# A change to a kernel

A Trainium2 kernel in Tile for eight cores. Each change is traced through the code before it is run; then its result is given, and at the end why.

## The inputs

From the reference program:

~~~python
kernel_name = 'mk_adaln_d1_jaxref_r4_3e8f2e'
~~~

The reference program's inputs, by name, type and shape, before any split over the cores:

~~~text
L0_attn_x: bfloat16 [4, 512, 512]
L0_attn_Wxproj: bfloat16 [257, 512]
L0_attn_Winproj: bfloat16 [128, 512]
L0_attn_Woutproj: bfloat16 [512, 128]
L0_attn_conv_w: bfloat16 [512, 1, 4]
L0_attn_conv_b: bfloat16 [512]
L0_attn_A_log: bfloat16 [128]
L0_attn_D: bfloat16 [512]
L0_ffn_w_router: bfloat16 [2, 512]
L0_ffn_w_fc: bfloat16 [2, 2048, 512]
L0_ffn_w_proj: bfloat16 [2, 512, 2048]
L0_c: bfloat16 [4, 512]
L0_wmod: bfloat16 [512, 3072]
~~~

## The kernel

This version passes the check below.

~~~python
import numpy as np
import concourse.bass as bass
import concourse.tile as tile
from concourse import mybir
from concourse.kernels.custom_comms.mesh import tile_mesh_alltoall_device
from concourse.libnrt import PhysicalAddress, get_dma_mask_from_physical
F32 = mybir.dt.float32
BF16 = mybir.dt.bfloat16
F16 = mybir.dt.float16
I32 = mybir.dt.int32
AF = mybir.ActivationFunctionType
ALU = mybir.AluOpType
ET = mybir.EngineType
L, D, S, H = 512, 512, 128, 2048
T = 256
DT = D // 128
HT = H // 128
BLK = 32
NS = 256 + BLK
XB = 128 - BLK
EPS = 1e-5
HM_SCALE = 1.0 / 64
PIECES = ((0, 1, 0, 256), (1, 2, 0, 256), (0, 1, 256, 512), (1, 2, 256, 512))
def input_shard_spec():
    b = ("core_a", "core_b")
    return {"L0_attn_x": (b, None, None), "L0_wmod": (None, b + ("hbm",))}
def kernel(tc, ins, outs):
    nc = tc.nc
    out = outs[0]
    g = lambda n: ins["L0_" + n]
    x, cvec, wmod = g("attn_x"), g("c"), g("wmod")
    Wx, Win, Wout = g("attn_Wxproj"), g("attn_Winproj"), g("attn_Woutproj")
    conv_w, conv_b, A_log, Dv = g("attn_conv_w"), g("attn_conv_b"), g("attn_A_log"), g("attn_D")
    w_r, w_fc, w_pj = g("ffn_w_router"), g("ffn_w_fc"), g("ffn_w_proj")
    V, A, G, P, SP = nc.vector, nc.scalar, nc.gpsimd, nc.tensor, nc.sync
    with (
        tc.sbuf_pool(name="sb", bufs=1) as sb,
        tc.sbuf_pool(name="wk", bufs=3) as wk,
        tc.psum_pool(name="ps", bufs=8) as ps,
    ):
        def psum(shape, dt=F32, name="ps"):
            return ps.tile(shape, dt, tag="bank", name=name)
        def st(shape, dt, name):
            return sb.tile(shape, dt, name=name)
        res = [st([128, j1 - j0, hi - lo], BF16, f"res{i}") for i, (j0, j1, lo, hi) in enumerate(PIECES)]
        every = [st([128, 8, j1 - j0, hi - lo], BF16, f"every{i}") for i, (j0, j1, lo, hi) in enumerate(PIECES)]
        with tc.manual_schedule(), nc.allow_non_contiguous_dma(reason="tiny vectors"):
            A.preload_act_table_set("natural_log_exp_and_others")
            ct = st([16, 128], BF16, "ct")
            SP.dma_start(out=ct[:], in_=cvec.rearrange("b (k p) -> (b k) p", p=128))
            cw = st([128, DT, 4], BF16, "cw")
            G.dma_start(out=cw[:], in_=conv_w[:, 0, :].rearrange("(k p) t -> p k t", p=128))
            wsh = st([128, DT, 384], BF16, "wsh")
            A.dma_start(out=wsh[:], in_=wmod.rearrange("(k p) n -> p k n", p=128))
            pid = SP.partition_id()
            half = pid % 2
            xq = st([3, D], BF16, "xq")
            SP.dma_start(out=xq[:], in_=x[0][bass.ds(half * (T - 3), 3), :])
            xo = st([128, 2, D], BF16, "xo")
            SP.dma_start(out=xo[:], in_=x[0].rearrange("(n p) d -> p n d", p=128)[:, bass.ds(half * 2, 2), :])
            winn = st([128, D], BF16, "winn")
            SP.dma_start(out=winn[:], in_=Win[:, :])
            wo = st([128, DT, S], BF16, "wo")
            SP.dma_start(out=wo[:], in_=Wout.rearrange("(k p) s -> p k s", p=128))
            rows = [st([n, 128], BF16, f"rows{n}") for n in (12, 9)]
            ROWS = ((0, 0, 4, Wx[2 * S].rearrange("(k p) -> k p", p=128)),
                    (0, 4, 12, w_r.rearrange("e (k p) -> (e k) p", p=128)),
                    (1, 0, 4, conv_b.rearrange("(k p) -> k p", p=128)),
                    (1, 4, 8, Dv.rearrange("(k p) -> k p", p=128)),
                    (1, 8, 9, A_log.rearrange("(o p) -> o p", o=1)))
            vecs = [st([128, n], F32, f"vecs{n}") for n in (12, 9)]
            wd, wrc = vecs[0][:, 0:4], vecs[0][:, 4:12].rearrange("p (e k) -> p e k", e=2)
            cbf, dv, al = vecs[1][:, 0:4], vecs[1][:, 4:8], vecs[1][:, 8:9]
            def row_load(i):
                t, lo, hi, src = ROWS[i]
                SP.dma_start(out=rows[t][lo:hi, :], in_=src)
            def to_vecs(t):
                n = rows[t].shape[0]
                pt = psum([128, 12], BF16, "pvec")
                P.transpose(pt[:, 0:n], rows[t][:], idb[0:n, 0:n])
                return lambda: V.tensor_copy(vecs[t][:], pt[:, 0:n])
            row_load(0)
            row_load(1)
            wfn = st([128, 4, D], BF16, "wfn")
            SP.dma_start(out=wfn[:], in_=w_fc[0, 0:512, :].rearrange("(n p) d -> p n d", p=128))
            tb = np.zeros((8, 128, 9), np.float32)
            for r in range(8):
                tb[r, :, 8] = r % 2
                if r % 2 == 0:
                    tb[r, :, r + 1] = 1
            tbl = nc.inline_tensor(tb)
            who = st([128, 1, 9], F32, "who")
            SP.dma_start(out=who[:], in_=tbl[bass.ds(pid, 1), :, :].rearrange("a p o -> p a o"))
            flag = who[:, 0, 8:9]
            for i in range(2, 5):
                row_load(i)
            wfT = st([128, 2, DT, H], BF16, "wfT")
            wpT = [st([128, 2, HT, 256], BF16, f"wpT{c}") for c in range(2)]
            wxT = st([128, DT, 2 * S], BF16, "wxT")
            winT = st([128, DT, S], BF16, "winT")
            def wf_load(e, lo, hi):
                SP.dma_start_transpose(out=wfT[:, e, :, lo:hi], in_=w_fc[e, lo:hi, :])
            def wpc(e, ht, lo, hi):
                return wpT[lo // 256][:, e, ht, lo % 256:(hi - 1) % 256 + 1]
            def wp_load(e, lo, hi):
                SP.dma_start_transpose(out=wpT[lo // 256][:, e, :, lo % 256:(hi - 1) % 256 + 1], in_=w_pj[e, lo:hi, :])
            silu_e = st([16, 128], F32, "silu_e")
            A.activation(silu_e[:], ct[:], AF.Exp, scale=-1.0)
            A.activation(silu_e[:], silu_e[:], AF.Ln, bias=1.0)
            A.activation(silu_e[:], silu_e[:], AF.Exp, scale=-1.0)
            warm = st([128, 512], BF16, "warm")
            V.memset(warm[:], 0.25)
            iota = st([128, 2, NS], F16, "iota")
            for j in range(2):
                for c0, c1, s0 in ((0, 128, 0), (128, 256, 128 + BLK), (256, NS, 128)):
                    G.iota(iota[:, j, c0:c1], pattern=[[1, c1 - c0]], base=s0 - 128 * j,
                           channel_multiplier=-1, allow_small_or_imprecise_dtypes=True)
            tok = st([128, 2], F32, "tok")
            G.iota(tok[:], pattern=[[128, 2]], base=0, channel_multiplier=1, allow_small_or_imprecise_dtypes=True)
            nst = st([128, 2], F32, "nst")
            G.iota(nst[:], pattern=[[-128, 2]], base=NS, channel_multiplier=-1, allow_small_or_imprecise_dtypes=True)
            ones_h = st([128, 128], F16, "ones_h")
            G.memset(ones_h[:], 1.0)
            eps_t = st([128, 1], F32, "eps_t")
            G.memset(eps_t[:], EPS)
            ones_f = st([128, 128], F32, "ones_f")
            G.memset(ones_f[:], 1.0)
            mones = st([128, 128], F16, "mones")
            G.memset(mones[:], -1.0)
            zero = st([128, T], F32, "zero")
            G.memset(zero[:], 0.0)
            perm = st([128, 2, 384], BF16, "perm")
            G.memset(perm[:, :, NS:], 0.0)
            yt = [st([128, 2, 128], BF16, f"yt{c}") for c in range(2)]
            for c in range(2):
                G.memset(yt[c][:, :, BLK:], 0.0)
            R = st([128, DT, 4], F16, "R")
            G.memset(R[:, :, 2], 1.0)
            G.memset(R[:, :, 3], 0.0)
            id16 = st([128, 128], F16, "id16")
            V.tensor_scalar(id16[:], iota[:, 0, 0:128], 0.0, None, ALU.is_equal)
            idb = st([128, 128], BF16, "idb")
            V.tensor_copy(idb[:], id16[:])
            po = [psum([128, D], F32, f"po{j}") for j in range(2)]
            small = psum([128, 32], F32, "small")
            warm_b = psum([128, 512], F32, "warm_b")
            def warmup(n, pt=warm_b):
                for i in range(n):
                    P.matmul(pt[:], warm[:, 0:128], warm[:], start=True, stop=True, skip_group_check=True)
            warmup(7)
            sc = st([128, 4, DT], F16, "sc")
            scr = st([16, 128], F16, "scr")
            msend = st([128, 8, 3], F32, "msend")
            mod = st([128, 8, 3], F32, "mod")
            modc = mod[:].rearrange("p r m -> p (r m)")
            sa_, ca_, ga_, sb_, cb_, gb_ = [modc[:, 4 * i:4 * i + 4] for i in range(6)]
            dk = [st([128, 4, 128], F16, f"dk{d}") for d in range(DT)]
            def taps(d, eng=V, ks=range(4)):
                for k in ks:
                    eng.tensor_scalar(dk[d][:, k, :], id16[:], cwf[:, d, k:k + 1], None, ALU.mult)
            cwf = st([128, DT, 4], F32, "cwf")
            A.copy(cwf[:], cw[:])
            def taps_a(d, ks):
                for k in ks:
                    A.activation(dk[d][:, k, :], id16[:], AF.Copy, scale=cwf[:, d, k:k + 1])
            taps_a(0, range(4))
            taps_a(2, (0, 1))
            tri = st([128, 2, 128], F16, "tri")
            trc = st([128, 128], F16, "trc")
            V.tensor_scalar(trc[:], iota[:, 0, 0:128], 0.0, -1.0, ALU.is_ge, ALU.mult)
            def tri_j(j):
                V.tensor_scalar(tri[:, j, :], id16[:], nst[:, j:j + 1], None, ALU.mult)
                V.tensor_add(tri[:, j, :], tri[:, j, :], trc[:])
            tri_j(0)
            V.tensor_mul(scr[:], silu_e[:], ct[:])
            pt16 = psum([128, 16], F16, "tpc")
            P.transpose(pt16[:], scr[:], id16[0:16, 0:16])
            tri_j(1)
            st6 = st([128, 3, 6], F32, "st6")
            mvq = st([3, 2], F32, "mvq")
            V.bn_stats(st6[0:3, 2, :], xq[:])
            V.tensor_copy(sc[:].rearrange("p b k -> p (b k)"), pt16[:])
            V.bn_aggr(mvq[:], st6[0:3, 2, :])
            warmup(1)
            pm = psum([128, 3, 4], F32, "pm")
            for m in range(3):
                for k in range(DT):
                    P.matmul(pm[:, m, :], wsh[:, k, m * 128:(m + 1) * 128], sc[:, :, k], start=k == 0, stop=k == DT - 1)
            xT = st([128, DT, T], BF16, "xT")
            ptx = psum([128, DT, T], BF16, "ptx")
            for d in range(DT):
                for j in range(2):
                    P.transpose(ptx[:, d, j * 128:(j + 1) * 128], xo[:, j, d * 128:(d + 1) * 128], idb[:])
            vec0 = to_vecs(0)
            pwin = psum([128, DT, S], BF16, "pwin")
            for d in range(DT):
                P.transpose(pwin[:, d, :], winn[:, d * 128:(d + 1) * 128], idb[:])
            for j in range(2):
                P.matmul(po[j][:], idb[:], xo[:, j, :], start=True, stop=False, skip_group_check=True)
            warmup(1)
            V.bn_stats(st6[:, 0, :], xo[:, 0, :])
            for h in range(2):
                V.tensor_copy(msend[:, h::2, :], pm[:].rearrange("p m b -> p b m"))
            tile_mesh_alltoall_device(tc, mod[:], msend[:], replica_groups=[list(range(8))])
            SP.dma_start_transpose(out=wxT[:], in_=Wx[0:2 * S, :])
            wf_load(0, 512, 1536)
            n16 = st([128, 2, D], F16, "n16")
            nq = st([3, D], F16, "nq")
            mv1 = st([128, 2, 2], F32, "mv1")
            rs1 = st([128, 2], F32, "rs1")
            rsq = st([3, 1], F32, "rsq")
            V.bn_aggr(mv1[:, 0, :], st6[:, 0, :])
            V.bn_stats(st6[:, 1, :], xo[:, 1, :])
            V.bn_aggr(mv1[:, 1, :], st6[:, 1, :])
            vec0()
            def rstd(o, var, n=128):
                A.activation(o, var, AF.Ln, bias=eps_t[0:n, :])
                A.activation(o, o, AF.Exp, scale=-0.5)
            rstd(rs1[:, 0:1], mv1[:, 0, 1:2])
            rstd(rsq[:], mvq[:, 1:2], 3)
            rstd(rs1[:, 1:2], mv1[:, 1, 1:2])
            A.copy(winT[:], pwin[:])
            taps_a(2, (2, 3))
            V.tensor_scalar(n16[:, 0, :], xo[:, 0, :], mv1[:, 0, 0:1], rs1[:, 0:1], ALU.subtract, ALU.mult)
            V.tensor_scalar(nq[:], xq[:], mvq[:, 0:1], rsq[:], ALU.subtract, ALU.mult)
            ca1 = st([128, 4], F32, "ca1")
            V.tensor_scalar(ca1[:], ca_, 1.0, None, ALU.add)
            V.tensor_scalar(n16[:, 1, :], xo[:, 1, :], mv1[:, 1, 0:1], rs1[:, 1:2], ALU.subtract, ALU.mult)
            taps(3, G, (0, 1))
            wdr = st([128, DT, 128], BF16, "wdr")
            G.tensor_copy(wdr[:], wd.unsqueeze(2).to_broadcast([128, DT, 128]))
            taps(3, G, (2, 3))
            ptt = [psum([128, 2, T], F16, f"tp{i}") for i in range(2)]
            for j in range(2):
                for d in range(DT):
                    P.transpose(ptt[d % 2][:, d // 2, j * 128:(j + 1) * 128], n16[:, j, d * 128:(d + 1) * 128], id16[:])
            ptq = psum([128, DT, 4], F16, "tpq")
            for d in range(DT):
                P.transpose(ptq[:, d, 0:3], nq[:, d * 128:(d + 1) * 128], id16[0:3, 0:3])
            caf = st([128, 4], F32, "caf")
            V.tensor_scalar(caf[:], ca_, 1.0, flag, ALU.add, ALU.mult)
            saf = st([128, 4], F32, "saf")
            V.tensor_scalar(saf[:], sa_, flag, None, ALU.mult)
            hTa = st([128, DT, T + 4], F16, "hT")
            for d in range(DT):
                o, i = hTa[:, d, 3:3 + T], ptt[d % 2][:, d // 2, :]
                if d % 2 == 0:
                    V.tensor_scalar(o, i, ca1[:, d:d + 1], sa_[:, d:d + 1], ALU.mult, ALU.add)
                else:
                    A.activation(o, i, AF.Identity, scale=ca1[:, d:d + 1], bias=sa_[:, d:d + 1])
            taps_a(1, (0,))
            A.copy(xT[:, 0:2, :], ptx[:, 0:2, :])
            hq = st([128, DT, 3], F32, "hq")
            V.tensor_mul(hq[:], ptq[:, :, 0:3], caf[:].unsqueeze(2).to_broadcast([128, DT, 3]))
            V.tensor_add(hTa[:, :, 0:3], hq[:], saf[:].unsqueeze(2).to_broadcast([128, DT, 3]))
            wdc = st([128, DT], F32, "wdc")
            G.tensor_sub(wdc[:], wrc[:, 1, :], wrc[:, 0, :])
            sb1 = st([128, 8], F32, "sb1")
            G.tensor_copy(sb1[:, 0:4], sb_)
            G.tensor_scalar(sb1[:, 4:8], cb_, 1.0, None, ALU.add)
            wrj = st([128, 2, DT], F32, "wrj")
            G.tensor_mul(wrj[:, 0, :], sb1[:, 4:8], wdc[:])
            G.tensor_mul(wrj[:, 1, :], sb1[:, 0:4], wdc[:])
            taps(1, G, (1,))
            gsrc = modc.rearrange("p (x y) -> p x y", y=12)[:, :, 8:12]
            g2 = st([128, 2, 4], F32, "g2")
            gab = st([128, 2, 4], F32, "gab")
            gtmp = st([128, 2, 4], F32, "gtmp")
            V.tensor_scalar(g2[:], gsrc, 2.0, None, ALU.mult)
            V.tensor_scalar(gab[:], gsrc, 0.0, 0.5, ALU.is_ge, ALU.subtract)
            V.scalar_tensor_tensor(gtmp[:], g2[:], -1.0, g2[:], ALU.mult, ALU.max)
            V.scalar_tensor_tensor(gab[:], gtmp[:], 0.5, gab[:], ALU.max, ALU.mult)
            ga, gcl = gab[:, 0, :], gab[:, 1, :]
            sp_ = st([128, 2], F32, "sp_")
            V.tensor_reduce(sp_[:], wrj[:], mybir.AxisListType.X, ALU.add)
            to_vecs(1)()
            taps(1, V, (2, 3))
            gas = st([128, DT], F32, "gas")
            G.tensor_scalar(gas[:], ga, 1.0 / HM_SCALE, None, ALU.mult)
            dg = st([128, DT], F32, "dg")
            G.tensor_mul(dg[:], ga, dv)
            wog = st([128, DT, S], F16, "wog")
            def wog_d(eng, d):
                eng.tensor_scalar(wog[:, d, :], wo[:, d, :], gas[:, d:d + 1], None, ALU.mult)
            wog_d(G, 0)
            wog_d(G, 1)
            xc = [st([128, T], F16, f"xc{d}") for d in range(DT)]
            pd = psum([128, T], F32, "pd")
            def conv(d, mid=None):
                pt = psum([128, T], F32, "conv")
                for k in (3, 0, 1, 2):
                    P.matmul(pt[:], dk[d][:, k, :], hTa[:, d, k:k + T], start=k == 3, stop=k == 2)
                if mid:
                    mid()
                if d == 3:
                    A.activation(xc[d][:], pt[:], AF.Identity, bias=cbf[:, d:d + 1])
                else:
                    V.tensor_scalar(xc[d][:], pt[:], cbf[:, d:d + 1], None, ALU.add)
            def proj(pt, w, i):
                for d in (0, 2, 3, 1):
                    P.matmul(pt[:], w[:, d, :], i(d), start=d == 0, stop=d == 1)
            own = lambda d: hTa[:, d, 3:T + 3]
            delta = st([128, T], F32, "delta")
            dA = st([128, T], F32, "dA")
            def step(ds):
                for d in ds:
                    P.matmul(pd[:], wdr[:, d, :], hTa[:, d, 3:T + 3], start=d == 0, stop=d == 3)
            step((0, 2, 1))
            conv(0, lambda: step((3,)))
            u = st([128, T], F32, "u")
            A.activation(u[:], pd[:], AF.Abs)
            A.activation(u[:], u[:], AF.Exp, scale=-1.0)
            A.activation(u[:], u[:], AF.Ln, bias=1.0)
            pS = small[:, 0:2]
            P.matmul(pS, ones_f[:], sp_[:], start=True, stop=True, skip_group_check=True)
            S01 = st([128, 2], F32, "S01")
            V.tensor_copy(S01[:], pS)
            S0m = st([128, 1], F32, "S0m")
            V.tensor_scalar(S0m[:], S01[:, 0:1], -1.0 / D, None, ALU.mult)
            a_neg = st([128, 1], F32, "a_neg")
            A.activation(a_neg[:], al, AF.Exp)
            S0n = st([128, 4], F32, "S0n")
            A.activation(S0n[:, 2:3], S01[:, 1:2], AF.Abs)
            conv(2)
            wrp = st([128, DT], F32, "wrp")
            G.tensor_scalar(wrp[:], wrj[:, 0, :], S0m[:], None, ALU.add)
            G.tensor_copy(R[:, :, 0], wrp[:])
            G.tensor_sub(R[:, :, 1], wrp[:], R[:, :, 0])
            RD32 = st([128, DT, 2], F32, "RD32")
            RD = st([128, DT, 4], F16, "RD")
            G.tensor_mul(RD32[:, :, 0], wrp[:], dg[:])
            G.tensor_copy(RD32[:, :, 1], dg[:])
            G.tensor_copy(RD[:, :, 0::2], RD32[:])
            G.tensor_sub(RD[:, :, 1::2], RD32[:], RD[:, :, 0::2])
            V.scalar_tensor_tensor(delta[:], pd[:], 0.0, u[:], ALU.max, ALU.add)
            conv(3)
            wpn = st([128, H], BF16, "wpn")
            A.dma_start(out=wpn[:, 0:H // 2], in_=w_pj[0, 0:128, 0:H // 2])
            A.dma_start(out=wpn[:, H // 2:], in_=w_pj[0, 0:128, H // 2:])
            A.copy(xT[:, 2:4, :], ptx[:, 2:4, :])
            conv(1)
            V.tensor_scalar(a_neg[:], a_neg[:], -1.0, None, ALU.mult)
            wog_d(V, 2)
            wog_d(V, 3)
            A.activation(dA[:], delta[:], AF.Exp, scale=a_neg[:])
            dD = st([128, DT, 128], F16, "dD")
            for d in range(2):
                G.tensor_scalar(dD[:, d, :], id16[:], dg[:, d:d + 1], None, ALU.mult)
            bup = st([128, T], F32, "bup")
            bu = st([128, T], F32, "bu")
            hs = st([128, T], F32, "hs")
            pB = psum([128, T], F32, "pB")
            proj(pB, wxT[:, :, 0:S], own)
            V.tensor_mul(bup[:], delta[:], pB[:])
            px = psum([128, T], F32, "px")
            proj(px, winT[:], lambda d: xc[d][:])
            V.tensor_mul(bu[:], px[:], bup[:])
            V.tensor_tensor_scan(hs[:], dA[:], bu[:], 0.0, ALU.mult, ALU.add)
            hsend = st([128, 8, 1], F32, "hsend")
            hrecv = st([128, 8, 1], F32, "hrecv")
            V.tensor_scalar(hsend[:, :, 0], who[:, 0, 0:8], hs[:, T - 1:T], None, ALU.mult)
            tile_mesh_alltoall_device(tc, hrecv[:], hsend[:], replica_groups=[list(range(8))])
            wf_load(0, 1536, 2048)
            wf_load(1, 0, 1024)
            wf_load(1, 1024, 2048)
            for p in ((0, 128, 256), (1, 0, 256), (0, 256, 512), (1, 256, 384), (1, 384, 512)):
                wp_load(*p)
            pC = psum([128, T], F32, "pC")
            proj(pC, wxT[:, :, S:2 * S], own)
            cs = st([128, T], F32, "cs")
            A.activation(cs[:], pC[:], AF.Copy, scale=HM_SCALE)
            for d in range(2, DT):
                A.activation(dD[:, d, :], id16[:], AF.Copy, scale=dg[:, d:d + 1])
            gb_rep = st([128, DT, 128], F16, "gb_rep")
            G.tensor_copy(gb_rep[:], gcl.unsqueeze(2).to_broadcast([128, DT, 128]))
            G.tensor_mul(S0n[:, 0:1], S01[:, 1:2], S0n[:, 2:3])
            G.tensor_copy(S0n[:, 1:2], S0n[:, 0:1])
            G.tensor_scalar(S0n[:, 3:4], S0n[:, 0:1], -1.0 / D, None, ALU.mult)
            pv = small[:, 4:8]
            for d in range(DT):
                P.matmul(pv, wog[:, d, :], R[:, d, :], start=d == 0, stop=d == DT - 1, skip_group_check=True)
            v0 = st([128, 4], F32, "v0")
            A.copy(v0[:], pv)
            def wf_group(d):
                pt = psum([128, 512], BF16, "tpwf")
                for n in range(4):
                    P.transpose(pt[:, n * 128:(n + 1) * 128], wfn[:, n, d * 128:(d + 1) * 128], idb[:])
                return lambda: A.copy(wfT[:, 0, d, 0:512], pt[:])
            def wp_group(i):
                pt = psum([128, 8, 128], BF16, "tpwp")
                for n in range(8):
                    P.transpose(pt[:, n, :], wpn[:, (i * 8 + n) * 128:(i * 8 + n + 1) * 128], idb[:])
                return pt, wpT[0][:, 0, i * 8:i * 8 + 8, 0:128]
            pw = psum([128, D], F16, "tpw")
            for d in range(DT):
                P.transpose(pw[:, d * 128:(d + 1) * 128], wog[:, d, :], id16[:])
            woT = st([128, D], F16, "woT")
            A.copy(woT[:], pw[:])
            wf_group(0)()
            wf_group(1)()
            qa = small[:, 8:16].rearrange("p (j q) -> p j q", j=2)
            qm = small[:, 16:20].rearrange("p (j q) -> p j q", j=2)
            for j in range(2):
                for d in range(DT):
                    P.matmul(qa[:, j, :], xT[:, d, j * 128:(j + 1) * 128], R[:, d, :], start=d + j == 0, stop=False,
                             skip_group_check=True)
                for d in range(DT):
                    P.matmul(qa[:, j, :], xc[d][:, j * 128:(j + 1) * 128], RD[:, d, :], start=False, stop=d == DT - 1,
                             skip_group_check=True)
            qc = st([128, 2, 4], F32, "qc")
            q0 = st([128, 2, 2], F32, "q0")
            qs = st([128, 2, 2], F32, "qs")
            wf_group(2)()
            for j in range(2):
                for d in range(DT):
                    P.matmul(po[j][:, d * 128:(d + 1) * 128], xc[d][:, j * 128:(j + 1) * 128], dD[:, d, :],
                             start=False, stop=False, skip_group_check=True)
            wf_group(3)()
            gbr = st([128, D], F32, "gbr")
            prow = psum([128, 512], F32, "row_gb")
            for d in range(DT):
                P.matmul(prow[:, d * 128:(d + 1) * 128], gb_rep[:, d, :], id16[:], start=True, stop=True, skip_group_check=True)
            A.copy(gbr[:], prow[:])
            v32 = st([128, 2], F32, "v32")
            V.tensor_add(v32[:], v0[:, 0::2], v0[:, 1::2])
            cum = st([128, T], F32, "cum")
            V.tensor_tensor_scan(cum[:], dA[:], zero[:], 1.0, ALU.mult, ALU.add)
            vv = st([128, 4], F16, "vv")
            V.tensor_copy(vv[:, 0::2], v32[:])
            V.tensor_copy(qc[:], qa)
            h0 = st([128, 1], F32, "h0")
            V.tensor_reduce(h0[:], hrecv[:, :, 0], mybir.AxisListType.X, ALU.add)
            V.tensor_sub(vv[:, 1::2], v32[:], vv[:, 0::2])
            V.tensor_add(q0[:], qc[:, :, 0::2], qc[:, :, 1::2])
            hm = st([128, T], F16, "hm")
            hf = st([128, T], F32, "hf")
            for j in range(2):
                js = slice(j * 128, (j + 1) * 128)
                V.scalar_tensor_tensor(hf[:, js], cum[:, js], h0[:], hs[:, js], ALU.mult, ALU.add)
            for j in range(2):
                js = slice(j * 128, (j + 1) * 128)
                V.tensor_mul(hm[:, js], hf[:, js], cs[:, js])
            warm_c = psum([128, 512], F32, "warm_c")
            def po_hm(j):
                P.matmul(po[j][:], hm[:, j * 128:(j + 1) * 128], woT[:], start=False, stop=True, skip_group_check=True)
            po_hm(0)
            for j in range(2):
                for k in range(2):
                    P.matmul(qm[:, j, :], hm[:, j * 128:(j + 1) * 128], vv[:, k::2], start=j + k == 0, stop=k == 1,
                             skip_group_check=True)
            po_hm(1)
            warmup(1, warm_c)
            wpa = wp_group(0)
            wpb = wp_group(1)
            junk = st([128, D], F32, "junk")
            ssq = st([128, 2], F32, "ssq")
            sm = st([128, 2], F32, "sm")
            za = st([128, 2], F32, "za")
            zz = st([128, 2], F32, "zz")
            n2 = [st([128, D], BF16, f"n2{j}") for j in range(2)]
            zq = qs[:, :, 0]
            for j in range(2):
                A.activation(junk[:], po[j][:], AF.Square, accum_out=ssq[:, j:j + 1])
            V.tensor_add(qs[:], qm, q0[:])
            V.tensor_scalar(sm[:], qs[:, :, 1], -1.0 / D, None, ALU.mult)
            V.scalar_tensor_tensor(za[:], zq, -1.0, zq, ALU.mult, ALU.max)
            em = st([128, 2], F32, "em")
            V.tensor_mul(em[:], sm[:], sm[:])
            V.tensor_mul(zz[:], za[:], zq)
            V.tensor_scalar(em[:], em[:], -1.0, EPS, ALU.mult, ALU.add)
            V.tensor_scalar(n2[0][:, 0:256], po[0][:, 0:256], sm[:, 0:1], None, ALU.add)
            V.scalar_tensor_tensor(zz[:], em[:], S0n[:, 1:2], zz[:], ALU.mult, ALU.add)
            e1 = st([128, 2], F16, "e1")
            V.scalar_tensor_tensor(e1[:], ssq[:], S0n[:, 3:4], zz[:], ALU.mult, ALU.is_lt)
            rsb = st([128, 2], BF16, "rsb")
            rsf = st([128, 2], F32, "rsf")
            rs2 = st([128, 2], F32, "rs2")
            for j in range(2):
                A.activation(rs2[:, j:j + 1], ssq[:, j:j + 1], AF.Ln, bias=em[:, j:j + 1], scale=1.0 / D)
            A.activation(rs2[:], rs2[:], AF.Exp, scale=-0.5)
            V.tensor_scalar(n2[0][:, 256:], po[0][:, 256:], sm[:, 0:1], None, ALU.add)
            A.activation(n2[1][:], po[1][:], AF.Identity, bias=sm[:, 1:2])
            pr = small[:, 20:23]
            P.matmul(pr[:, 0:1], tri[:, 0, :], e1[:, 0:1], start=True, stop=True, skip_group_check=True)
            P.matmul(pr[:, 1:2], mones[:], e1[:, 0:1], start=True, stop=False, skip_group_check=True)
            P.matmul(pr[:, 1:2], tri[:, 1, :], e1[:, 1:2], start=False, stop=True, skip_group_check=True)
            P.matmul(pr[:, 2:3], ones_h[:], e1[:, 0:1], start=True, stop=False, skip_group_check=True)
            P.matmul(pr[:, 2:3], ones_h[:], e1[:, 1:2], start=False, stop=True, skip_group_check=True)
            pos = pr
            for j in range(2):
                V.tensor_scalar(perm[:, j, 0:NS], iota[:, j, :], pos[:, j:j + 1], rs2[:, j:j + 1], ALU.is_equal, ALU.mult)
            eo_i = st([128, 1], I32, "eo_i")
            A.copy(wpa[1], wpa[0][:])
            h2T = st([128, DT, NS], BF16, "h2T")
            permT = st([128, 3, T], BF16, "permT")
            parts = ((0, 128), (128, NS))
            gb = [[psum([128, 2, hi - lo], F32, f"gat{lo}{i}") for i in range(2)] for lo, hi in parts]
            for b, (lo, hi) in enumerate(parts):
                for j in range(2):
                    for d in range(DT):
                        P.matmul(gb[b][d // 2][:, d % 2, :], n2[j][:, d * 128:(d + 1) * 128], perm[:, j, lo:hi],
                                 start=j == 0 and d % 2 == 0, stop=j == 1, skip_group_check=True)
                for d in (0, 2, 1, 3):
                    o, i = h2T[:, d, lo:hi], gb[b][d // 2][:, d % 2, :]
                    if d >= 2:
                        V.tensor_scalar(o, i, sb1[:, 4 + d:5 + d], sb1[:, d:d + 1], ALU.mult, ALU.add)
                    else:
                        A.activation(o, i, AF.Identity, scale=sb1[:, 4 + d:5 + d], bias=sb1[:, d:d + 1])
            A.copy(wpb[1], wpb[0][:])
            V.tensor_scalar(eo_i[:], pos[:, 2:3], 128.5, None, ALU.is_gt)
            posc = st([128, 2], F32, "posc")
            V.tensor_copy(posc[:], pos[:, 0:2])
            nd = st([128, 1], F32, "nd")
            V.tensor_scalar(nd[:], pos[:, 2:3], 128.0, None, ALU.subtract)
            V.tensor_mul(nd[:], nd[:], nd[:])
            ext_i = st([128, 1], I32, "ext_i")
            V.tensor_scalar(ext_i[:], nd[:], BLK * BLK + 0.5, None, ALU.is_gt)
            z = st([128, 2], F32, "z")
            V.tensor_copy(rsb[:], rs2[:])
            V.tensor_copy(rsf[:], rsb[:])
            V.tensor_mul(z[:], zq, rs2[:])
            x1 = st([128, 2, D], F32, "x1")
            A.copy(x1[:, 0, :], po[0][:])
            V.tensor_copy(x1[:, 1, :], po[1][:])
            pw_ = st([128, 2], F32, "pw_")
            A.activation(pw_[:], z[:], AF.Abs, bias=S01[:, 1:2])
            A.activation(pw_[:], pw_[:], AF.Exp, scale=-1.0)
            V.tensor_scalar_add(pw_[:], pw_[:], 1.0)
            V.tensor_mul(pw_[:], pw_[:], rsf[:])
            V.reciprocal(pw_[:], pw_[:])
            COL = ((0, 128), (128, 128), (256, BLK))
            aT = [st([128, HT, w], BF16, f"aT{b}") for b, (_, w) in enumerate(COL)]
            def of_e(a):
                return a.rearrange("p o n -> p (o n)")
            def fc(pt, e, h, w, hts):
                for i, ht in enumerate(hts):
                    for d in range(DT):
                        P.matmul(pt[:, i * w:(i + 1) * w], wfT[:, e, d, ht * 128:(ht + 1) * 128], h(d),
                                 start=d == 0, stop=d == DT - 1)
            pend = []
            def act_end():
                if pend:
                    V.tensor_mul(*pend.pop())
            def act(pt, out):
                n = pt.shape[0]
                hb = wk.tile([128, 512], BF16, name="hb")[0:n, :]
                mx = wk.tile([128, 512], BF16, name="mx")[0:n, :]
                A.copy(hb, pt)
                V.tensor_scalar(mx, hb, 0.25, None, ALU.mult)
                act_end()
                V.tensor_max(mx, mx, hb)
                pend.append((out, mx, hb))
            def chosen(fn):
                with tc.If(eo > 0) as cmp:
                    fn(1)
                with cmp.Else():
                    fn(0)
            def flat(a):
                return a.rearrange("p h t -> p (h t)")
            hcol = lambda b: (lambda d: h2T[:, d, COL[b][0]:COL[b][0] + COL[b][1]])
            for e in range(2):
                for h4 in range(HT // 4):
                    pt = psum([128, 512], F32, "fc")
                    fc(pt, e, hcol(e), 128, range(h4 * 4, h4 * 4 + 4))
                    act(pt[:], flat(aT[e][:, h4 * 4:(h4 + 1) * 4, :]))
                    if e == h4 == 0:
                        ptp3 = psum([128, 3, T], BF16, "tpp")
                        for j in range(2):
                            for b, c0 in enumerate((0, 128, 256)):
                                P.transpose(ptp3[:, b, j * 128:(j + 1) * 128], perm[:, j, c0:c0 + 128], idb[:])
                        A.copy(permT[:], ptp3[:])
            eo = P.value_load(eo_i[0:1, 0:1], min_val=0, max_val=1)
            pts = psum([128, 512], F32, "fc")
            chosen(lambda e: fc(pts, e, hcol(2), BLK, range(HT)))
            act(pts[:], flat(aT[2][:]))
            act_end()
            CS = ((0, 256), (256, 384), (384, 512))
            ys = [[st([128, hi - lo], BF16, f"ys{c}{e}") for e in range(2)] for c, (lo, hi) in enumerate(CS)]
            yo = st([128, D], BF16, "yo")
            def proj_e(c, e, mid=None):
                lo, hi = CS[c]
                pt = psum([128, hi - lo], F32, "pj")
                for ht in range(HT):
                    if mid and ht == HT // 2:
                        mid()
                    P.matmul(pt[:], aT[e][:, ht, :], wpc(e, ht, lo, hi), start=ht == 0, stop=ht == HT - 1)
                V.tensor_mul(ys[c][e][:], pt[:], gbr[:, lo:hi])
            def proj_o(c):
                pt = psum([128, 2, BLK], F32, "pj")
                def part(e):
                    for k in range(2):
                        for ht in range(HT):
                            P.matmul(pt[:, k, :], wpT[c][:, e, ht, k * 128:(k + 1) * 128], aT[2][:, ht, :],
                                     start=ht == 0, stop=ht == HT - 1, skip_group_check=True)
                chosen(part)
                V.tensor_mul(yt[c][:, :, 0:BLK], pt[:], gcl[:, 2 * c:2 * c + 2].unsqueeze(2).to_broadcast([128, 2, BLK]))
                def back():
                    py = psum([128, 256], BF16, "tpo")
                    for k in range(2):
                        P.transpose(py[:, k * 128:(k + 1) * 128], yt[c][:, k, :], idb[:])
                    A.copy(yo[:, c * 256:(c + 1) * 256], py[:])
                return back
            def fin(pts, c, blks, first, last):
                lo, hi = CS[c]
                for j in range(2):
                    for blk in blks:
                        y = yo[:, lo:hi] if blk == 2 else ys[c][blk][:]
                        P.matmul(pts[j][:], permT[:, blk, j * 128:(j + 1) * 128], y, start=blk == first, stop=blk == last)
            def fin_out(pts, c):
                lo, hi = CS[c]
                for j in range(2):
                    r = res[lo // 256 * 2 + j][:, 0, lo % 256:(hi - 1) % 256 + 1]
                    V.scalar_tensor_tensor(r, pts[j][:], pw_[:, j:j + 1], x1[:, j, lo:hi], ALU.mult, ALU.add)
            proj_e(0, 0)
            proj_e(0, 1)
            back = proj_o(0)
            proj_e(1, 0)
            back()
            pb = st([128, 2], F32, "pb")
            aX = st([128, HT, XB], BF16, "aX")
            pTX = st([XB, T], BF16, "pTX")
            yX = st([XB, D], BF16, "yX")
            def corr_x(lo, hi, pt):
                py = pt[0:XB, 0:hi - lo]
                for ht in range(HT):
                    P.matmul(py, aX[:, ht, :], of_e(wpT[lo // 256][:, bass.ds(eo, 1), ht, :]), start=ht == 0,
                             stop=ht == HT - 1)
                V.tensor_mul(yX[:, lo:hi], py, gbr[0:XB, lo:hi])
            def add_x(lo, hi, pts):
                for j in range(2):
                    pt = pts[j][:, 0:hi - lo]
                    P.matmul(pt, pTX[:, j * 128:(j + 1) * 128], yX[:, lo:hi], start=True, stop=True)
                    V.scalar_tensor_tensor(x1[:, j, lo:hi], pt, pb[:, j:j + 1], x1[:, j, lo:hi], ALU.mult, ALU.add)
            ext = nc.values_load(ext_i[0:1, 0:1], engines=[ET.PE, ET.Activation, ET.DVE], min_val=0, max_val=1)
            with tc.If(ext > 0):
                xs = st([128, 2], F32, "xs")
                xa = st([128, 2], F32, "xa")
                xe = st([128, 2], F32, "xe")
                bad = st([128, 2], F32, "bad")
                V.tensor_add(xa[:], posc[:], tok[:])
                V.tensor_scalar(xs[:], xa[:], -2.0, NS - 1.0, ALU.mult, ALU.add)
                V.tensor_copy(xe[:], e1[:])
                V.tensor_mul(xs[:], xs[:], xe[:])
                V.tensor_add(xs[:], xs[:], xa[:])
                V.tensor_scalar(xs[:], xs[:], 128.0 + BLK, None, ALU.subtract)
                V.tensor_scalar(bad[:], xs[:], 0.0, None, ALU.is_ge)
                V.tensor_scalar(xs[:], xs[:], tok[:, 0:1], None, ALU.subtract)
                permX = st([128, 2, XB], BF16, "permX")
                for j in range(2):
                    V.tensor_scalar(permX[:, j, :], iota[:, 0, 0:XB], xs[:, j:j + 1], rsf[:, j:j + 1], ALU.is_equal, ALU.mult)
                hX = st([128, DT, XB], BF16, "hX")
                ptg_x = psum([128, 512], F32, "gatX")
                for d in range(DT):
                    pt = ptg_x[:, d * XB:(d + 1) * XB]
                    for j in range(2):
                        P.matmul(pt, n2[j][:, d * 128:(d + 1) * 128], permX[:, j, :], start=j == 0, stop=j == 1)
                    V.tensor_scalar(hX[:, d, :], pt, sb1[:, 4 + d:5 + d], sb1[:, d:d + 1], ALU.mult, ALU.add)
                aXt = st([XB, H], BF16, "aXt")
                ptf_x = [psum([128, 512], F32, "fcX") for _ in range(2)]
                ptp = psum([128, 1024], BF16, "tpX")
                for i in range(4):
                    pt = ptf_x[i % 2][0:XB, :]
                    for d in range(DT):
                        P.matmul(pt, hX[:, d, :], of_e(wfT[:, bass.ds(eo, 1), d, i * 512:(i + 1) * 512]), start=d == 0,
                                 stop=d == DT - 1)
                    act(pt, aXt[:, i * 512:(i + 1) * 512])
                    act_end()
                for i in range(2):
                    for ht in range(8):
                        P.transpose(ptp[:, ht * XB:(ht + 1) * XB], aXt[:, (i * 8 + ht) * 128:(i * 8 + ht + 1) * 128],
                                    idb[0:XB, 0:XB])
                    V.tensor_copy(flat(aX[:, i * 8:(i + 1) * 8, :]), ptp[:, 0:8 * XB])
                for j in range(2):
                    P.transpose(ptp[0:XB, j * 128:(j + 1) * 128], permX[:, j, :], idb[:])
                V.tensor_copy(pTX[:], ptp[0:XB, 0:T])
                corr_x(0, 256, ptf_x[0])
                V.tensor_mul(pb[:], pw_[:], bad[:])
                add_x(0, 256, (ptf_x[1], ptg_x))
                V.tensor_sub(pw_[:], pw_[:], pb[:])
            f0 = [psum([128, 256], F32, "fin") for j in range(2)]
            fin(f0, 0, (0, 1, 2), 0, 2)
            fin_out(f0, 0)
            proj_e(2, 0)
            proj_e(1, 1)
            with tc.If(ext > 0):
                ptx2 = [psum([128, 256], F32, "finX") for j in range(2)]
                corr_x(256, 512, ptx2[0])
                add_x(256, 512, (ptx2[1], ptx2[0]))
            back = proj_o(1)
            f1 = [psum([128, 128], F32, "fin") for j in range(2)]
            f2 = [psum([128, 128], F32, "fin") for j in range(2)]
            proj_e(2, 1, back)
            fin(f1, 1, (0, 1, 2), 0, 2)
            fin_out(f1, 1)
            fin(f2, 2, (0, 2), 0, 1)
            fin(f2, 2, (1,), 0, 1)
            fin_out(f2, 2)
        outv = out.rearrange("b (h j p) d -> p (b h) j d", h=2, j=2)
        with tc.collective(replica_groups=[list(range(8))], shared_outs=[e[:] for e in every], sems=len(PIECES)) as cc:
            recv = list(cc.sems)
            for arm in tc.SwitchCoreId([ET.Pool, ET.SP], n=128):
                rank = arm.logical % 8
                if rank == 0:
                    tot = 0
                    for r in range(1, 8):
                        tot += bin(_mask(arm, r, 0)).count("1")
                    cc.wait_entry_barrier(synchronizes=[e[:] for e in every])
                    for i, (j0, j1, lo, hi) in enumerate(PIECES):
                        nc.gpsimd.dma_start(out=outv[:, 0, j0:j1, lo:hi], in_=res[i][:])
                        cc.wait_inc(recv[i], tot, acquire=[every[i][:]])
                        nc.sync.dma_start(out=outv[:, 1:8, j0:j1, lo:hi], in_=every[i][:, 1:8])
                else:
                    pa = _core(arm, 0)
                    for i in range(len(PIECES)):
                        cc.remote_dma(every[i][:, rank], res[i][:], remote_sem=recv[i], pid=pa.pnc, routing_id=pa.rid,
                                      dma_engine_mask=_mask(arm, rank, 0))
def _core(arm, r):
    from concourse.libnrt import logical_to_physical_core_id
    lg = arm.logical - arm.logical % 8 + r
    return PhysicalAddress.from_phys(logical_to_physical_core_id(lg), node_id=arm.pa.node_id)
def _mask(arm, src, dst):
    return get_dma_mask_from_physical(_core(arm, src).phys, _core(arm, dst).phys)
~~~

## The check

Each version is built for the chip and then run in the instruction-level simulator with its race detector on. The run must end, and the outputs must be finite and agree with the reference within bounds. A version can fail by a data race, a semaphore race, a deadlock, NaN or inf, wrong values, a read of memory that it has not written, or a refusal by the build. The simulator fills memory that was never written with NaN and refuses most reads of bytes that still belong to an earlier tile. Tile gives a tile its slot at its first write; tiles of one tag take their slots in the order in which the code first writes them, while other ready work may be reordered; a deadlock over slots is found when the kernel is built.

## Change 1, to the kernel above

~~~diff
--- before.py
+++ after.py
@@ -62,27 +62,20 @@
             SP.dma_start(out=winn[:], in_=Win[:, :])
             wo = st([128, DT, S], BF16, "wo")
             SP.dma_start(out=wo[:], in_=Wout.rearrange("(k p) s -> p k s", p=128))
-            rows = [st([n, 128], BF16, f"rows{n}") for n in (12, 9)]
+            rows = [st([n, 128], BF16, f"rows{n}") for n in (16, 5)]
             ROWS = ((0, 0, 4, Wx[2 * S].rearrange("(k p) -> k p", p=128)),
                     (0, 4, 12, w_r.rearrange("e (k p) -> (e k) p", p=128)),
-                    (1, 0, 4, conv_b.rearrange("(k p) -> k p", p=128)),
-                    (1, 4, 8, Dv.rearrange("(k p) -> k p", p=128)),
-                    (1, 8, 9, A_log.rearrange("(o p) -> o p", o=1)))
-            vecs = [st([128, n], F32, f"vecs{n}") for n in (12, 9)]
+                    (0, 12, 16, conv_b.rearrange("(k p) -> k p", p=128)),
+                    (1, 0, 4, Dv.rearrange("(k p) -> k p", p=128)),
+                    (1, 4, 5, A_log.rearrange("(o p) -> o p", o=1)))
+            vecs = [st([128, n], F32, f"vecs{n}") for n in (16, 5)]
             wd, wrc = vecs[0][:, 0:4], vecs[0][:, 4:12].rearrange("p (e k) -> p e k", e=2)
-            cbf, dv, al = vecs[1][:, 0:4], vecs[1][:, 4:8], vecs[1][:, 8:9]
+            cbf, dv, al = vecs[0][:, 12:16], vecs[1][:, 0:4], vecs[1][:, 4:5]
             def row_load(i):
                 t, lo, hi, src = ROWS[i]
                 SP.dma_start(out=rows[t][lo:hi, :], in_=src)
-            def to_vecs(t):
-                n = rows[t].shape[0]
-                pt = psum([128, 12], BF16, "pvec")
-                P.transpose(pt[:, 0:n], rows[t][:], idb[0:n, 0:n])
-                return lambda: V.tensor_copy(vecs[t][:], pt[:, 0:n])
             row_load(0)
             row_load(1)
-            wfn = st([128, 4, D], BF16, "wfn")
-            SP.dma_start(out=wfn[:], in_=w_fc[0, 0:512, :].rearrange("(n p) d -> p n d", p=128))
             tb = np.zeros((8, 128, 9), np.float32)
             for r in range(8):
                 tb[r, :, 8] = r % 2
@@ -92,8 +85,11 @@
             who = st([128, 1, 9], F32, "who")
             SP.dma_start(out=who[:], in_=tbl[bass.ds(pid, 1), :, :].rearrange("a p o -> p a o"))
             flag = who[:, 0, 8:9]
-            for i in range(2, 5):
-                row_load(i)
+            row_load(2)
+            wfn = st([128, 4, D], BF16, "wfn")
+            SP.dma_start(out=wfn[:], in_=w_fc[0, 0:512, :].rearrange("(n p) d -> p n d", p=128))
+            row_load(3)
+            row_load(4)
             wfT = st([128, 2, DT, H], BF16, "wfT")
             wpT = [st([128, 2, HT, 256], BF16, f"wpT{c}") for c in range(2)]
             wxT = st([128, DT, 2 * S], BF16, "wxT")
@@ -147,7 +143,7 @@
             def warmup(n, pt=warm_b):
                 for i in range(n):
                     P.matmul(pt[:], warm[:, 0:128], warm[:], start=True, stop=True, skip_group_check=True)
-            warmup(7)
+            warmup(6)
             sc = st([128, 4, DT], F16, "sc")
             scr = st([16, 128], F16, "scr")
             msend = st([128, 8, 3], F32, "msend")
@@ -175,35 +171,38 @@
             V.tensor_mul(scr[:], silu_e[:], ct[:])
             pt16 = psum([128, 16], F16, "tpc")
             P.transpose(pt16[:], scr[:], id16[0:16, 0:16])
+            warmup(1)
             tri_j(1)
             st6 = st([128, 3, 6], F32, "st6")
             mvq = st([3, 2], F32, "mvq")
+            V.tensor_copy(sc[:].rearrange("p b k -> p (b k)"), pt16[:])
             V.bn_stats(st6[0:3, 2, :], xq[:])
-            V.tensor_copy(sc[:].rearrange("p b k -> p (b k)"), pt16[:])
             V.bn_aggr(mvq[:], st6[0:3, 2, :])
-            warmup(1)
             pm = psum([128, 3, 4], F32, "pm")
             for m in range(3):
                 for k in range(DT):
                     P.matmul(pm[:, m, :], wsh[:, k, m * 128:(m + 1) * 128], sc[:, :, k], start=k == 0, stop=k == DT - 1)
+            for h in range(2):
+                V.tensor_copy(msend[:, h::2, :], pm[:].rearrange("p m b -> p b m"))
+            warmup(2)
             xT = st([128, DT, T], BF16, "xT")
             ptx = psum([128, DT, T], BF16, "ptx")
             for d in range(DT):
                 for j in range(2):
                     P.transpose(ptx[:, d, j * 128:(j + 1) * 128], xo[:, j, d * 128:(d + 1) * 128], idb[:])
-            vec0 = to_vecs(0)
-            pwin = psum([128, DT, S], BF16, "pwin")
+            pwv = psum([128, 640], BF16, "pwin")
+            pwin = pwv[:, 0:512].rearrange("p (d s) -> p d s", d=DT)
             for d in range(DT):
                 P.transpose(pwin[:, d, :], winn[:, d * 128:(d + 1) * 128], idb[:])
             for j in range(2):
                 P.matmul(po[j][:], idb[:], xo[:, j, :], start=True, stop=False, skip_group_check=True)
+            P.transpose(pwv[:, 512:528], rows[0][:], idb[0:16, 0:16])
             warmup(1)
             V.bn_stats(st6[:, 0, :], xo[:, 0, :])
-            for h in range(2):
-                V.tensor_copy(msend[:, h::2, :], pm[:].rearrange("p m b -> p b m"))
             tile_mesh_alltoall_device(tc, mod[:], msend[:], replica_groups=[list(range(8))])
             SP.dma_start_transpose(out=wxT[:], in_=Wx[0:2 * S, :])
             wf_load(0, 512, 1536)
+            wf_load(0, 1536, 2048)
             n16 = st([128, 2, D], F16, "n16")
             nq = st([3, D], F16, "nq")
             mv1 = st([128, 2, 2], F32, "mv1")
@@ -212,14 +211,14 @@
             V.bn_aggr(mv1[:, 0, :], st6[:, 0, :])
             V.bn_stats(st6[:, 1, :], xo[:, 1, :])
             V.bn_aggr(mv1[:, 1, :], st6[:, 1, :])
-            vec0()
+            V.tensor_copy(vecs[0][:], pwv[:, 512:528])
             def rstd(o, var, n=128):
                 A.activation(o, var, AF.Ln, bias=eps_t[0:n, :])
                 A.activation(o, o, AF.Exp, scale=-0.5)
             rstd(rs1[:, 0:1], mv1[:, 0, 1:2])
             rstd(rsq[:], mvq[:, 1:2], 3)
             rstd(rs1[:, 1:2], mv1[:, 1, 1:2])
-            A.copy(winT[:], pwin[:])
+            A.copy(winT[:], pwin)
             taps_a(2, (2, 3))
             V.tensor_scalar(n16[:, 0, :], xo[:, 0, :], mv1[:, 0, 0:1], rs1[:, 0:1], ALU.subtract, ALU.mult)
             V.tensor_scalar(nq[:], xq[:], mvq[:, 0:1], rsq[:], ALU.subtract, ALU.mult)
@@ -273,7 +272,6 @@
             ga, gcl = gab[:, 0, :], gab[:, 1, :]
             sp_ = st([128, 2], F32, "sp_")
             V.tensor_reduce(sp_[:], wrj[:], mybir.AxisListType.X, ALU.add)
-            to_vecs(1)()
             taps(1, V, (2, 3))
             gas = st([128, DT], F32, "gas")
             G.tensor_scalar(gas[:], ga, 1.0 / HM_SCALE, None, ALU.mult)
@@ -306,6 +304,8 @@
                 for d in ds:
                     P.matmul(pd[:], wdr[:, d, :], hTa[:, d, 3:T + 3], start=d == 0, stop=d == 3)
             step((0, 2, 1))
+            P.transpose(pwv[:, 528:533], rows[1][:], idb[0:5, 0:5])
+            V.tensor_copy(vecs[1][:], pwv[:, 528:533])
             conv(0, lambda: step((3,)))
             u = st([128, T], F32, "u")
             A.activation(u[:], pd[:], AF.Abs)
@@ -335,8 +335,6 @@
             V.scalar_tensor_tensor(delta[:], pd[:], 0.0, u[:], ALU.max, ALU.add)
             conv(3)
             wpn = st([128, H], BF16, "wpn")
-            A.dma_start(out=wpn[:, 0:H // 2], in_=w_pj[0, 0:128, 0:H // 2])
-            A.dma_start(out=wpn[:, H // 2:], in_=w_pj[0, 0:128, H // 2:])
             A.copy(xT[:, 2:4, :], ptx[:, 2:4, :])
             conv(1)
             V.tensor_scalar(a_neg[:], a_neg[:], -1.0, None, ALU.mult)
@@ -356,11 +354,13 @@
             proj(px, winT[:], lambda d: xc[d][:])
             V.tensor_mul(bu[:], px[:], bup[:])
             V.tensor_tensor_scan(hs[:], dA[:], bu[:], 0.0, ALU.mult, ALU.add)
+            V.memset(wpn[:, 0:1], 0.0)
             hsend = st([128, 8, 1], F32, "hsend")
             hrecv = st([128, 8, 1], F32, "hrecv")
             V.tensor_scalar(hsend[:, :, 0], who[:, 0, 0:8], hs[:, T - 1:T], None, ALU.mult)
             tile_mesh_alltoall_device(tc, hrecv[:], hsend[:], replica_groups=[list(range(8))])
-            wf_load(0, 1536, 2048)
+            SP.dma_start(out=wpn[:, 0:H // 2], in_=w_pj[0, 0:128, 0:H // 2])
+            SP.dma_start(out=wpn[:, H // 2:], in_=w_pj[0, 0:128, H // 2:])
             wf_load(1, 0, 1024)
             wf_load(1, 1024, 2048)
             for p in ((0, 128, 256), (1, 0, 256), (0, 256, 512), (1, 256, 384), (1, 384, 512)):
@@ -677,10 +677,10 @@
                 V.tensor_mul(pb[:], pw_[:], bad[:])
                 add_x(0, 256, (ptf_x[1], ptg_x))
                 V.tensor_sub(pw_[:], pw_[:], pb[:])
+            proj_e(2, 0)
             f0 = [psum([128, 256], F32, "fin") for j in range(2)]
             fin(f0, 0, (0, 1, 2), 0, 2)
             fin_out(f0, 0)
-            proj_e(2, 0)
             proj_e(1, 1)
             with tc.If(ext > 0):
                 ptx2 = [psum([128, 256], F32, "finX") for j in range(2)]
~~~

### Trace

1. Hunks, in order.
 - Rows and vecs are regrouped from 12+9 to 16+5. `conv_b` moves to `rows[0][12:16]`, `cbf` becomes `vecs[0][:, 12:16]`, `dv` becomes `vecs[1][:, 0:4]`, `al` becomes `vecs[1][:, 4:5]`. `to_vecs` is removed with its "pvec" tiles of tag "bank".
 - The `wfn` load moves behind `who` and `row_load(2)`; loads 3 and 4 follow it.
 - Warmups go from 7 to 6, with one after `pt16` and two after `pm`. The `sc` copy goes ahead of `bn_stats`, and the `msend` copies move up behind the `pm` matmuls.
 - `pwin` becomes a view of a 640-column BF16 tile `pwv`; columns 512:528 take the `rows[0]` transpose.
 - `wf_load(0, 1536, 2048)` moves from behind the second all-to-all to behind the first.
 - `vec0()` becomes a copy from `pwv[:, 512:528]`; `winT` is copied from the view.
 - `to_vecs(1)()` is removed after `V.tensor_reduce(sp_[:], ...)`. A transpose into `pwv[:, 528:533]` and a copy into `vecs[1]` are added after `step((0, 2, 1))`.
 - The `wpn` loads move from the Activation queue to SP, behind the second all-to-all, with `V.memset(wpn[:, 0:1], 0.0)` before them.
 - `proj_e(2, 0)` moves ahead of `fin(f0, ...)`.

2. Row regrouping. `rows[0]` has 16 partitions: loads 0, 1 and 2 fill 0:4, 4:12 and 12:16. `rows[1]` has 5: loads 3 and 4 fill 0:4 and 4:5. All five loads stand ahead of both transposes in the text, so every row is written before it is read. The identities `idb[0:16, 0:16]` and `idb[0:5, 0:5]` match the partition counts, and 16 and 5 output columns match the views. `wrc` still covers columns 4:12.

3. Does `pwv` stay within one bank? 640 columns at 2 bytes are 1280 bytes, under 2048. The 5-column transpose starts at element 528, byte 1056, a multiple of 4. By the Trainium skill's PSUM page, an odd-count transpose of 2-byte elements pairs the last slot with zero, so element 533 becomes 0; nothing reads column 533. The transposes do clear the bank's written-bits, but only transposes go to this bank and none accumulates. `po` accumulates in its own bank. No damage follows.

4. Slots of tag "bank", by first write: `warm_b` 1, `pt16` 2, `pm` 3, `ptx` 4, `pwv` 5, `po[0]` 6, `po[1]` 7, `ptt[0]` 8. `ptt[1]` then takes the slot of `pt16`, free after the `sc` copy, and `ptq` that of `pm`, free after the `msend` copies. `pd` takes that of `warm_b`, whose last writer is the `warmup(1)` before the all-to-all. At `step` the eight held tiles are `ptx`, `pwv`, `po` twice, `ptt` twice, `ptq` and `pd`. `conv(0)` takes a `ptt` slot, released by the `hTa` reads, which need only `mod` and the statistics. `small` and `conv(2)` follow with the other `ptt` and `ptq`. The longer life of `pwv` ends at the `vecs[1]` copy, ahead of `conv(0)` in the text. No cycle over slots appears.

5. `vecs[0]`: `V.tensor_copy(vecs[0][:], pwv[:, 512:528])` stands before `wdr` (reads `wd`), `wdc` (reads `wrc`) and the `conv` biases (read `cbf`). All of its readers are behind the writer.

6. `vecs[1]`: who reads `al` and `dv`, and where? `A.activation(a_neg[:], al, AF.Exp)` stands after `conv(0, ...)`, hence after the new copy. `dv` is read by `G.tensor_mul(dg[:], ga, dv)`. That line stands after `taps(1, V, (2, 3))` and before `wog_d(G, 0)`, the definitions of `conv`, `proj` and `step`, and the call `step((0, 2, 1))`. The new writer `V.tensor_copy(vecs[1][:], pwv[:, 528:533])` comes only after that call.
 Formerly `to_vecs(1)()` stood before `taps(1, V, (2, 3))`, so the write preceded the read. Now the read precedes the only write.

7. Could some dependency still put the write first? Dependences are taken from the order in which the instructions are traced. At the read of `dv` no earlier access to `vecs[1]` exists, so there is no write to wait for. The later copy becomes a write after a read, and is held until the multiply has ended. `vecs[1]` comes from the `sb` pool with `bufs=1` under its own name, and nothing else writes columns 0:4: no memset, no DMA. `dv` is a view of the same tile, so binding the name early does not help. On every schedule that keeps the dependences, `dg` is therefore computed from bytes that no instruction has written.

8. What follows from that read: the tile has no written contents, and a tile gets its slot only at its first write, so the access either meets a tile without a slot or reads the NaN fill. `dg` then feeds `RD32`, `RD`, `dD`, the `qa` sums and `po`, so NaN would spread into the outputs; the unwritten read comes ahead of all of that.

9. `msend` and `sc` moves. The `msend` copies follow all `pm` matmuls and precede the all-to-all. The `sc` copy still follows the `pt16` transpose and precedes the `pm` matmuls. Both stay in order.

10. `wpn` and `wf_load`. The memset writes column 0, and the first SP load rewrites columns 0:1024 behind it as a write after a write on tracked bytes. The second load fills 1024:2048. The readers are the `wp_group` transposes, far below both. The moved `wf_load` writes `wfT[:, 0, :, 1536:2048]`, disjoint from the 512:1536 load and from the `wf_group` copies at 0:512, and it is read only in `fc` and in the `ext` branch.

11. `proj_e(2, 0)` reads `aT[0]`, `wpT[1]` and `gbr`, all written earlier, and writes `ys[2][0]`, read only by `fin(f2, ...)`. Its "pj" tile comes ahead of the "fin" pair and is released by its own multiply. No trouble.

12. Weighing: slots, shapes and the other moves hold. The certain fault is `G.tensor_mul(dg[:], ga, dv)`, which now comes before the only write of `vecs[1]`. Its first form is a read of memory that was never written; NaN further on would be a consequence. The forecast is a failure by that read.

Verdict before the run: it reads memory that it has not written, or goes out of bounds (chance of passing: 3 in 100).

### Result

The version read memory that it had not written, or went out of bounds.

~~~text
concourse.bass_interp.WorkerFailure: Worker process crashed during simulation: 1 (exit code 1), 3 (exit code 1), 4 (exit code 1), 5 (exit code 1), 6 (exit code 1), 7 (exit code 1), 8 (exit code 1)
Worker 1 raised RuntimeError: Attempt to read data for sbuf tensor vecs5_133 (id: 24) accessed memory that's uninitialized
(The other workers' errors are in this exception's `raised`, and on stderr.)
~~~

## Trying a fix

Step 6 already found this fault: Worker 1's uninitialized read of vecs5_133 (id 24) matches `G.tensor_mul(dg[:], ga, dv)`. A repair must put that read behind the `vecs[1]` copy; moving only the multiply keeps the late transpose in `pwv`. The `al` read is already behind it.

~~~diff
--- before.py
+++ after.py
@@ -277,5 +277,4 @@
             G.tensor_scalar(gas[:], ga, 1.0 / HM_SCALE, None, ALU.mult)
             dg = st([128, DT], F32, "dg")
-            G.tensor_mul(dg[:], ga, dv)
             wog = st([128, DT, S], F16, "wog")
             def wog_d(eng, d):
@@ -307,4 +306,5 @@
             P.transpose(pwv[:, 528:533], rows[1][:], idb[0:5, 0:5])
             V.tensor_copy(vecs[1][:], pwv[:, 528:533])
+            G.tensor_mul(dg[:], ga, dv)
             conv(0, lambda: step((3,)))
             u = st([128, T], F32, "u")
~~~

The multiply now depends on the copy that fills `vecs[1]`, and every reader of `dg` (`RD32`, `RD`, `dD`) stands later. The new wait of GpSimd on the transpose closes no cycle: `step` needs `wdr` and `hTa`, both issued earlier, and the two `wog_d(G, ...)` calls need only `gas` and `wo`. No tile or slot is added. The remaining risk is a second fault in the moved loads or `pwv`, which the crash hid. Chance of passing: 88 in 100.

The patched version passed the check.

The run confirms that placing the multiply behind the `vecs[1]` copy ends the fault; the patched version was not run on a chip. The patch cures it and keeps the late transpose. It gives up only the freedom of `dg` to be computed before `step`. Writing `vecs[1]` before the multiply would also do. In the forecast, "every reader of `dg` (`RD32`, `RD`, `dD`)" is false for `RD`, which is filled from `RD32`.

## Why change 1 failed

The deciding rule comes from the code's order and the check: a read needs an earlier write, and the simulator refuses most reads of unwritten bytes, here that of the multiply. Before the change, `to_vecs(1)()` stood above the multiply and protected it.

A chip would be harmed too: by the code, `dg` would be formed from stale SBUF bytes and flow into `RD` and `dD`, hence the outputs (not run).

The trace in hindsight. The forecast was right. Steps 6 and 7 decided it.

Step 8 left open whether the access would meet "a tile without a slot" or unwritten bytes: the message reports an uninitialized read, which settles that doubt for the second.

The recounts hold: 640 columns of BF16 are 1280 bytes, and element 528 starts at byte 1056. Step 4's slot order rested partly on builder behaviour; the patched version keeps the same bank tile with its late transpose, and was built and passed. No second fault showed.

To carry over. When a change moves the only instruction that fills a tile, list every read through each alias of that tile, on every engine, and check that each stands below the new write in the code.
